# A change to a kernel

A Trainium2 kernel in raw Bass. Each change is traced through the code before it is run; then its result is given, and at the end why.

## The inputs

From the reference program:

~~~python
kernel_name = 'mk_flamingo_gated_d1_seqx_r4_794a13'
~~~

The reference program's inputs, by name, type and shape:

~~~text
x: float32 [2, 1024, 256]
ctx_768: float32 [2, 77, 192]
mask_BxS2_bk0: bool [2, 77]
g_xattn: float32 [1]
g_ffn: float32 [1]
L0_xattn_W_q: float32 [256, 512]
L0_xattn_W_k: float32 [192, 512]
L0_xattn_W_v: float32 [192, 512]
L0_xattn_W_o: float32 [512, 256]
L0_xattn_b_o: float32 [256]
L0_ffn_fast_b: float32 [16, 16]
L0_ffn_w_fc: float32 [1024, 256]
L0_ffn_w_proj: float32 [256, 1024]
L0_ffn_u: float32 [1024, 16]
L0_ffn_v: float32 [16, 256]
L0_ffn_gate: float32 []
~~~

## The kernel

This version passes the check below. Parts that the changes do not touch are left out, as marked.

~~~python
from contextlib import ExitStack
import concourse.bass as bass
from concourse import mybir
ALU = mybir.AluOpType
ACT = mybir.ActivationFunctionType
AX = mybir.AxisListType
F32 = mybir.dt.float32
F32R = mybir.dt.float32r
BF16 = mybir.dt.bfloat16
U8 = mybir.dt.uint8
P = 128
LN_EPS = 1e-5
SCALE_FLOOR = 1e-5
MASKED = -3.38e38
def block_kernel(nc, x, context, mask, g_xattn, g_ffn, w_q, w_k, w_v, w_o, b_o, fast_b, w_fc, w_proj,
                 u, v, gate, out):
    B, SEQ, D = x.shape
    J, C = context.shape[1:]
    INNER = w_q.shape[1]
    DH = 64
    HEADS = INNER // DH
    HID = w_fc.shape[0]
    RANK = u.shape[1]
    TT = 4
    TOK = TT * P
    NS = B * SEQ // TOK
    SPB = SEQ // TOK
    GROUPS = 4
    GP = P // GROUPS
    KD = D // P
    KI = INNER // P
    KH = HID // P
    HJ = HEADS * J
    HALF = HJ // 2
    BJ = B * J
    KC = (HJ + P - 1) // P
    CH = C // 2
    LASTROWS = HJ - (KC - 1) * P
    ATTN_SCALE = DH ** -0.5
    RING = 4
    ctx = ExitStack()
    with ctx:
        def sb(name, shape, dt=F32):
            return ctx.enter_context(nc.sbuf_tensor(name, shape, dt))
        def sem(name):
            return ctx.enter_context(nc.semaphore(name))
        with ExitStack() as passing:
            def early(name, shape, dt=F32):
                return passing.enter_context(nc.sbuf_tensor(name, shape, dt))
# ... lines 50 to 56 left out
        pT_hi = sb("pT_hi", [P, KC, TOK], F32R)
        pT_lo = sb("pT_lo", [P, KC, TOK], F32R)
# ... lines 59 to 74 left out
        x_sb = sb("x_sb", [P, NS, TT, D])
# ... lines 76 to 82 left out
        ident = sb("ident", [P, P])
# ... lines 84 to 107 left out
        xn = sb("xn", [P, TT, D])
# ... lines 109 to 111 left out
        moments1 = sb("moments1", [P, TT, 2])
        var1 = sb("var1", [P, TT])
        rstd1 = sb("rstd1", [P, TT])
# ... lines 115 to 122 left out
        probs = sb("probs", [P, TT, HJ])
        ps_s = ctx.enter_context(nc.psum_tensor("ps_s", [P, 2, 512], F32))
        ps_t = ctx.enter_context(nc.psum_tensor("ps_t", [P, 2, 512], F32))
        ps_h = ctx.enter_context(nc.psum_tensor("ps_h", [P, 2, 512], F32))
        ps_o = ctx.enter_context(nc.psum_tensor("ps_o", [P, 2, 512], F32))
# ... lines 128 to 137 left out
        a_filled, a_hi_done, a_lo_done, vo_filled, vo_hi_done, vo_lo_done = map(
            sem, ("a_filled", "a_hi_done", "a_lo_done", "vo_filled", "vo_hi_done", "vo_lo_done"))
# ... lines 140 to 148 left out
        ln1_stats, ln1_moments, ln1_var, ln1_rstd, shift1_done, xn_ready = map(
            sem, ("ln1_stats", "ln1_moments", "ln1_var", "ln1_rstd", "shift1_done", "xn_ready"))
        ln2_stats, ln2_moments, ln2_var, ln2_rstd, x2n_ready = map(
            sem, ("ln2_stats", "ln2_moments", "ln2_var", "ln2_rstd", "x2n_ready"))
        t_filled, t_hi_done, t_lo_done = map(sem, ("t_filled", "t_hi_done", "t_lo_done"))
        s_filled, max_done, shifted, exp_done, sum_done, inv_done, p_ready, p_last_ready = map(
            sem, ("s_filled", "max_done", "shifted", "exp_done", "sum_done", "inv_done", "p_ready", "p_last_ready"))
        o_filled, x2_done = map(sem, ("o_filled", "x2_done"))
        h_filled, relu_done, square_done, act_square_done, square_even_done, square_odd_done, r2_hi_done, r2_lo_done = map(
            sem, ("h_filled", "relu_done", "square_done", "act_square_done", "square_even_done", "square_odd_done", "r2_hi_done", "r2_lo_done"))
        y_filled, y_scaled_done, y_added, y_last_added = map(
            sem, ("y_filled", "y_scaled_done", "y_added", "y_last_added"))
        x_dram = x.rearrange("b (s p t) d -> (b s) p (t d)", p=P, t=TT)
        out_dram = out.rearrange("b (s p t) d -> (b s) p (t d)", p=P, t=TT)
        PER_S = KC + 2 * KD
        def probs_fill(i, c):
            return KD + PER_S * i + c
        def ln1_fill(i, k):
            return KD + PER_S * i + KC + k
        def ln2_fill(i, k, last):
            return KD + PER_S * i + KC + k + (0 if last else KD)
        LN2_PARTS = (slice(0, TT - 1), slice(TT - 1, TT))
        A_BANKS = (7, 0, 1, 4, 5, 6, 7, 0)
        VO_BANKS = (2, 3, 4, 5, 3)
        SCORES0 = (ps_s, ps_o, ps_s, ps_o)
        POOL_SQUARES = (0, 1, 2, 4, 5, 6)
        ACT_SQUARES = (3, 7)
        def squares_before(f, m):
            return len(POOL_SQUARES) * f + POOL_SQUARES.index(m)
        def batch(i):
            return i // SPB
        ATTN_BANKS = (1, 1, 0, 1)
        FFN_BANKS = (0, 0, 1, 0)
        LAST_BANKS = (0, 1, 0, 1)
        block = ctx.enter_context(nc.Block())
        @block.sync
        def _(sp):
# ... lines 186 to 188 left out
            sp.dma_start(wq_sb[:], w_q.rearrange("(k p) n -> p k n", p=P)).then_inc(wq_in, 16)
            sp.dma_start(x_sb[:, 0].rearrange("p t d -> p (t d)"), x_dram[0]).then_inc(x_in[0], 16)
            sp.dma_start(wv_sb[:], w_v.rearrange("(k p) n -> p k n", p=CH)).then_inc(wv_in, 16)
            sp.dma_start(mask_row[:], mask.rearrange("(a b) j -> a b j", a=1)).then_inc(mask_in, 16)
# ... lines 193 to 203 left out
            for s in range(1, NS):
                sp.dma_start(x_sb[:, s].rearrange("p t d -> p (t d)"), x_dram[s]).then_inc(x_in[s], 16)
            with sp.Fori(0, NS - 1) as s:
                sp.wait_ge(y_added, TT * s + TT)
                sp.dma_start(out_dram[s], x_sb[:, s].rearrange("p t d -> p (t d)")).then_inc(out_stored, 16)
            for t in range(TT):
                sp.wait_ge(y_last_added, t + 1)
                sp.dma_start(out_dram[NS - 1, :, t * D:(t + 1) * D], x_sb[:, NS - 1, t]).then_inc(out_stored, 16)
            sp.wait_ge(out_stored, 16 * (NS - 1 + TT))
        @block.gpsimd
        def _(pool):
            pool.memset(ctx_sb[:], 0.0).then_inc(pads_ready, 1)
            pool.memset(ident[:], 0.0).then_inc(consts_ready, 1)
            pool.wait_ge(consts_ready, 1)
            pool.affine_select(out=ident[:], in_=ident[:], compare_op=ALU.not_equal, fill=1.0, base=0,
# ... lines 219 to 230 left out
            def rstd1_step(i):
                pool.wait_ge(ln1_var, i + 1)
                pool.tensor_tensor(rstd1[:], var1[:], minus_half[:], ALU.pow).then_inc(ln1_rstd, 1)
            def rstd2_step(i, part):
                pool.wait_ge(ln2_var, 2 * i + part + 1)
                tiles = LN2_PARTS[part]
                pool.tensor_tensor(rstd2[:, tiles], var2[:, tiles], minus_half[:, tiles], ALU.pow).then_inc(ln2_rstd, 1)
            def normalise(i, t):
                pool.wait_ge(inv_done, TT * i + t + 1)
                p3 = probs[:, t].rearrange("p (h j) -> p h j", h=HEADS)
                pool.tensor_tensor(p3, p3, inv_sum[:, t].unsqueeze(2).to_broadcast([P, HEADS, J]),
                                   ALU.mult).then_inc(p_ready, 1)
            def square_step(f, m, head=False):
                pool.wait_ge(relu_done, KH * f + m + 1)
                if not (head and m < RING):
                    pool.wait_ge(r2_lo_done, KH * f + m - RING + 1)
                pool.tensor_tensor(square[:, m % RING], relu[:, m % RING], relu[:, m % RING],
                                   ALU.mult).then_inc(square_done, 1)
            def add_step(f, t):
                pool.wait_ge(y_scaled_done, TT * f + t + 1)
                pool.tensor_tensor(x_sb[:, f, t], y_scaled[:, t % 2], x_sb[:, f, t], ALU.add).then_inc(y_added, 1)
            rstd1_step(0)
            pool.wait_ge(mask_in, 16)
# ... lines 254 to 258 left out
            def below1_step(t):
                pool.wait_ge(scale1_done, 3)
                pool.tensor_scalar(below1[:, t], wfc_sb[:, t], scale1[:, t, 2:3], None, ALU.is_lt).then_inc(below1_done, 1)
            def below2_step(k):
                pool.wait_ge(scale2_done, 2)
                pool.tensor_scalar(below2[:, k], wproj_sb[:, k], scale2[:, k, 2:3], None, ALU.is_lt).then_inc(below2_done, 1)
            for t in range(5):
                below1_step(t)
            normalise(0, 0)
            for t in range(5, KH):
                below1_step(t)
            normalise(0, 1)
            below2_step(0)
            normalise(0, 2)
            rstd1_step(1)
            below2_step(1)
            rstd2_step(0, 0)
            rstd2_step(0, 1)
            def both(i, last=False, head=False):
                f = i - 1
                square_step(f, 0, head)
                square_step(f, 1, head)
                normalise(i, 0)
                square_step(f, 2, head)
                normalise(i, 1)
                square_step(f, 4)
                normalise(i, 2)
                square_step(f, 5)
                square_step(f, 6)
                if not last:
                    rstd1_step(i + 1)
                add_step(f, 0)
                rstd2_step(i, 0)
                rstd2_step(i, 1)
                for t in range(1, TT):
                    add_step(f, t)
# ... lines 295 to 304 left out
        def _(act):
            def split_hi(f, k, to):
                act.wait_ge(t_filled, f + 1)
                act.activation(to, k, ACT.Identity).then_inc(t_hi_done, 1)
            def split_ln(fill, to):
                for k in range(KD):
                    split_hi(fill(k), ps_t[:, (1 + k) % 2], to[:, k])
            def split_probs(i, c):
                split_hi(probs_fill(i, c), ps_t[:, c % 2], pT_hi[:, c])
            def exp_heads(t):
                act.wait_ge(max_done, t + 1)
                for h in range(HEADS):
                    half, g = divmod(h, HEADS // 2)
                    last = act.activation(probs[:, t, h * J:(h + 1) * J], SCORES0[t][:, half, g * J:(g + 1) * J], ACT.Exp,
                                          bias=neg_max[:, t, h:h + 1], accum_out=row_sum[:, t, h:h + 1])
                last.then_inc(exp_done, 1)
            def exp_step(i, t):
                act.wait_ge(shifted, TT * (i - 1) + t + 1)
                act.activation(probs[:, t], probs[:, t], ACT.Exp).then_inc(exp_done, 1)
            def relu_step(f, m, head=False):
                act.wait_ge(h_filled, KH * f + m + 1)
                if m - RING in POOL_SQUARES:
                    act.wait_ge(square_done, squares_before(f, m - RING) + 1)
                elif m < RING and m + RING in POOL_SQUARES and not head:
                    act.wait_ge(square_done, squares_before(f - 1, m + RING) + 1)
                act.activation(relu[:, m % RING], ps_h[:, m % 2], ACT.Relu, scale=scale1[:, m, 0:1]).then_inc(relu_done, 1)
            def normalise_xn(i):
                act.wait_ge(shift1_done, i)
                for t in range(TT):
                    last = act.activation(xn[:, t], x_sb[:, i, t], ACT.Identity, bias=shift1[:, t:t + 1],
                                          scale=rstd1[:, t:t + 1])
                last.then_inc(xn_ready, 1)
            def z_hi(f):
                act.wait_ge(z_filled, f + 1)
                act.activation(z[:], ps_h[:, 1], ACT.Identity).then_inc(z_hi_done, 1)
            def square_full(f, m, head=False):
                act.wait_ge(relu_done, KH * f + m + 1)
                if not (head and m < RING):
                    act.wait_ge(r2_lo_done, KH * f + m - RING + 1)
                act.activation(square[:, m % RING], relu[:, m % RING], ACT.Square).then_inc(act_square_done, 1)
            def square_hi(f, m):
                act.wait_ge(relu_done, KH * f + m + 1)
                act.activation(r2_hi[:, m], relu[:, m % RING], ACT.Square).then_inc(r2_hi_done, 1)
# ... lines 348 to 387 left out
            def vo_step(n):
                act.wait_ge(vo_filled, n + 1)
                act.activation(vo_hi[:, 2 * n:2 * n + 2], banks[VO_BANKS[n]].rearrange("p (k d) -> p k d", k=2),
                               ACT.Identity, scale=tanh_g[:, 0:1]).then_inc(vo_hi_done, 1)
# ... lines 392 to 405 left out
            for n in range(2):
                act.wait_ge(uT_filled, n + 1)
                act.activation(uT[:, 4 * n:4 * n + 4], banks[4 + n].rearrange("p (t n) -> p t n", t=4),
                               ACT.Identity).then_inc(uT_hi_done, 1)
            split_probs(0, 2)
            split_probs(0, 3)
            act.wait_ge(bvT_filled, 1)
            act.activation(bvT[:], banks[1][:, 0:KD * P].rearrange("p (k n) -> p k n", k=KD),
                           ACT.Identity).then_inc(bvT_hi_done, 1)
            split_probs(0, 4)
            for k in range(KD):
                act.wait_ge(w1T_filled, k + 1)
                act.activation(w1T[:, k], banks[k].bitcast(BF16).rearrange("p (t n) -> p t n", t=KH),
                               ACT.Identity).then_inc(w1T_ready, 1)
            for n in range(2):
                act.wait_ge(w2T_filled, n + 1)
                act.activation(w2T[:, 4 * n:4 * n + 4], ps_h[:, n].bitcast(BF16).rearrange("p (t d) -> p t d", t=4),
                               ACT.Identity).then_inc(w2T_ready, 1)
            normalise_xn(1)
            split_ln(lambda k: ln1_fill(0, k), xnT_hi)
            split_ln(lambda k: ln2_fill(0, k, False), x2nT_hi)
            def both(i, last=False, head=False):
                f = i - 1
                z_hi(f)
                exp_step(i, 0)
                relu_step(f, 0, head)
                square_hi(f, 0)
                exp_step(i, 1)
                relu_step(f, 1, head)
                square_hi(f, 1)
                relu_step(f, 2, head)
                square_hi(f, 2)
                exp_step(i, 2)
                relu_step(f, 3, head)
                square_hi(f, 3)
                square_full(f, 3, head)
                relu_step(f, 4)
                square_hi(f, 4)
                relu_step(f, 5)
                exp_step(i, 3)
                square_hi(f, 5)
                relu_step(f, 6)
                square_hi(f, 6)
                relu_step(f, 7)
                split_probs(i, 0)
                split_probs(i, 1)
                square_hi(f, 7)
                square_full(f, 7)
                split_probs(i, 2)
                split_probs(i, 3)
                split_probs(i, 4)
                if not last:
                    normalise_xn(i + 1)
                    split_ln(lambda k: ln1_fill(i, k), xnT_hi)
                split_ln(lambda k: ln2_fill(i, k, last), x2nT_hi)
            both(1, head=True)
            with act.Fori(2, NS - 1) as i:
# ... lines 463 to 471 left out
        def _(dve):
            def settled():
                dve.wait_ge(ident_ready, 1)
            def ln1_stats_step(i, t):
                settled()
                dve.bn_stats(stats1[:, t], x_sb[:, i, t]).then_inc(ln1_stats, 1)
            def ln1_moments_step(i):
                dve.wait_ge(ln1_stats, TT * i + TT)
                settled()
                for t in range(TT):
                    last = dve.bn_aggr(moments1[:, t], stats1[:, t])
                last.then_inc(ln1_moments, 1)
                dve.wait_ge(ln1_moments, i + 1)
                dve.tensor_scalar(var1[:], moments1[:, :, 1], LN_EPS, None, ALU.add).then_inc(ln1_var, 1)
            def shift1_step(i):
                dve.wait_ge(ln1_rstd, i + 1)
                settled()
                dve.scalar_tensor_tensor(out=shift1[:], in0=moments1[:, :, 0], scalar=-1.0, in1=rstd1[:],
                                         op0=ALU.mult, op1=ALU.mult).then_inc(shift1_done, 1)
            def ln1_normalise():
                dve.wait_ge(ln1_rstd, 1)
                for t in range(TT):
                    last = dve.tensor_scalar(xn[:, t], x_sb[:, 0, t], moments1[:, t, 0:1], rstd1[:, t:t + 1],
                                             ALU.subtract, ALU.mult)
                last.then_inc(xn_ready, 1)
            def residual(i, t):
                dve.wait_ge(o_filled, TT * i + t + 1)
                dve.tensor_tensor(x_sb[:, i, t], ps_o[:, ATTN_BANKS[t], 0:D], x_sb[:, i, t], ALU.add).then_inc(x2_done, 1)
                dve.wait_ge(x2_done, TT * i + t + 1)
                settled()
                dve.bn_stats(stats2[:, t], x_sb[:, i, t]).then_inc(ln2_stats, 1)
                dve.wait_ge(ln2_stats, TT * i + t + 1)
                settled()
                dve.bn_aggr(moments2[:, t], stats2[:, t]).then_inc(ln2_moments, 1)
            def ln2_var_step(i, part):
                tiles = LN2_PARTS[part]
                dve.wait_ge(ln2_moments, TT * i + tiles.stop)
                dve.tensor_scalar(var2[:, tiles], moments2[:, tiles, 1], LN_EPS, None, ALU.add).then_inc(ln2_var, 1)
            def ln2_normalise(i, part):
                dve.wait_ge(ln2_rstd, 2 * i + part + 1)
                for t in range(LN2_PARTS[part].start, LN2_PARTS[part].stop):
                    last = dve.tensor_scalar(x2n[:, t], x_sb[:, i, t], moments2[:, t, 0:1], rstd2[:, t:t + 1],
                                             ALU.subtract, ALU.mult)
                last.then_inc(x2n_ready, 1)
            def split_lo(f, ps, hi, lo):
                dve.wait_ge(t_hi_done, f + 1)
                dve.tensor_tensor(lo, ps, hi.bitcast(F32), ALU.subtract).then_inc(t_lo_done, 1)
            def split_probs(i, c):
                split_lo(probs_fill(i, c), ps_t[:, c % 2], pT_hi[:, c], pT_lo[:, c])
            def split_xn(i, k):
                split_lo(ln1_fill(i, k), ps_t[:, (1 + k) % 2], xnT_hi[:, k], xnT_lo[:, k])
            def split_x2n(i, k, last=False):
                split_lo(ln2_fill(i, k, last), ps_t[:, (1 + k) % 2], x2nT_hi[:, k], x2nT_lo[:, k])
            heads4 = ps_s[:, :, 0:HALF].rearrange("p b (h j) -> p b h j", h=HEADS // 2)
            def shift_step(i, t):
                dve.wait_ge(s_filled, TT * i + t + 1)
                dve.tensor_reduce(neg_max[:, t], heads4, AX.X, ALU.max, negate=True).then_inc(max_done, 1)
                dve.wait_ge(max_done, TT * i + t + 1)
                shift = neg_max[:, t].rearrange("p (b h) -> p b h", b=2).unsqueeze(3).to_broadcast([P, 2, HEADS // 2, J])
                dve.tensor_tensor(probs[:, t].rearrange("p (b h j) -> p b h j", b=2, h=HEADS // 2), heads4, shift,
                                  ALU.add).then_inc(shifted, 1)
            def sum_step(i, t):
                dve.wait_ge(exp_done, TT * i + t + 1)
                dve.tensor_reduce(row_sum[:, t], probs[:, t].rearrange("p (h j) -> p h j", h=HEADS), AX.X,
                                  ALU.add).then_inc(sum_done, 1)
                dve.wait_ge(sum_done, TT * (i - 1) + t + 1)
                dve.reciprocal(inv_sum[:, t], row_sum[:, t]).then_inc(inv_done, 1)
            def normalise_last(i):
                dve.wait_ge(inv_done, TT * i + TT)
                p3 = probs[:, TT - 1].rearrange("p (h j) -> p h j", h=HEADS)
                dve.tensor_tensor(p3, p3, inv_sum[:, TT - 1].unsqueeze(2).to_broadcast([P, HEADS, J]),
                                  ALU.mult).then_inc(p_last_ready, 1)
            def z_lo(f):
                dve.wait_ge(z_hi_done, f + 1)
                rows = slice(2 * GP, 3 * GP)
                dve.tensor_tensor(z[rows], ps_h[rows, 1], z[rows].bitcast(F32), ALU.subtract).then_inc(z_ready, 1)
            def split_square(f, m):
                if m in POOL_SQUARES:
                    dve.wait_ge(square_done, squares_before(f, m) + 1)
                else:
                    dve.wait_ge(act_square_done, len(ACT_SQUARES) * f + ACT_SQUARES.index(m) + 1)
                dve.wait_ge(r2_hi_done, KH * f + m + 1)
                dve.tensor_tensor(r2_lo[:, m], square[:, m % RING], r2_hi[:, m].bitcast(F32),
                                  ALU.subtract).then_inc(r2_lo_done, 1)
            def y_step(f, t, head=False):
                dve.wait_ge(y_filled, TT * f + t + 1)
                if not (head and t < 2):
                    dve.wait_ge(y_added, TT * f + t - 1)
                dve.tensor_tensor(y_scaled[:, t % 2], ps_o[:, FFN_BANKS[t], 0:D], col_scale[:],
                                  ALU.mult).then_inc(y_scaled_done, 1)
            dve.wait_ge(x_in[0], 16)
            for t in range(TT):
                ln1_stats_step(0, t)
            ln1_moments_step(0)
            ln1_normalise()
            dve.tensor_copy(ident_bf[:], ident[:]).then_inc(ident_bf_ready, 1)
            dve.tensor_copy(select[:], ident[0:RANK, 0:GP].unsqueeze(1).to_broadcast([RANK, GROUPS, GP])).then_inc(select_ready, 1)
            for n in range(KD * KI):
                c, m = divmod(n, KD)
                dve.wait_ge(a_hi_done, n + 1)
                view = [a[:, m, :, 2 * c * J:2 * (c + 1) * J].rearrange("p b (h j) -> p h b j", h=2) for a in (a_lo, a_hi)]
                dve.tensor_tensor(view[0], banks[A_BANKS[n]][:, 0:2 * BJ].rearrange("p (h b j) -> p h b j", h=2, b=B),
                                  view[1].bitcast(F32), ALU.subtract).then_inc(a_lo_done, 1)
            for k in range(KD):
                split_lo(k, ps_t[:, (1 + k) % 2], xnT_hi[:, k], xnT_lo[:, k])
            dve.wait_ge(wfc_in, 16)
            dve.tensor_reduce(scale1[:, :, 0], wfc_sb[:], AX.X, ALU.add, apply_absolute_value=True).then_inc(scale1_done, 1)
# ... lines 579 to 583 left out
            def ternary1(t):
                dve.wait_ge(below1_done, t + 1)
                dve.scalar_tensor_tensor(out=tern1[:, t], in0=wfc_sb[:, t], scalar=scale1[:, t, 1:2], in1=below1[:, t],
                                         op0=ALU.is_gt, op1=ALU.subtract).then_inc(tern1_done, 1)
            def max_step(t):
                dve.wait_ge(s_filled, t + 1)
                heads = SCORES0[t][:, :, 0:HALF].rearrange("p b (h j) -> p b h j", h=HEADS // 2)
                dve.tensor_reduce(neg_max[:, t], heads, AX.X, ALU.max, negate=True).then_inc(max_done, 1)
            def inv_step(t):
                dve.wait_ge(exp_done, t + 1)
                dve.reciprocal(inv_sum[:, t], row_sum[:, t]).then_inc(inv_done, 1)
            def vo_step(n):
                dve.wait_ge(vo_hi_done, n + 1)
                dve.scalar_tensor_tensor(out=vo_lo[:, 2 * n:2 * n + 2],
                                         in0=banks[VO_BANKS[n]].rearrange("p (k d) -> p k d", k=2),
                                         scalar=tanh_g[:, 0:1], in1=vo_hi[:, 2 * n:2 * n + 2].bitcast(F32),
                                         op0=ALU.mult, op1=ALU.subtract).then_inc(vo_lo_done, 1)
            max_step(0)
            dve.wait_ge(abs2_done, KD)
# ... lines 603 to 642 left out
            for n in range(2):
                rows = slice(GP, 2 * GP)
                dve.tensor_tensor(uT[rows, 4 * n:4 * n + 4], banks[4 + n][rows].rearrange("p (t n) -> p t n", t=4),
                                  uT[rows, 4 * n:4 * n + 4].bitcast(F32), ALU.subtract).then_inc(uT_ready, 1)
            split_probs(0, 2)
            split_probs(0, 3)
            dve.wait_ge(bvT_hi_done, 1)
            cols = slice(3 * GP, 4 * GP)
            dve.tensor_tensor(bvT[:, :, cols], banks[1][:, 0:KD * P].rearrange("p (k n) -> p k n", k=KD)[:, :, cols],
                              bvT[:, :, cols].bitcast(F32), ALU.subtract).then_inc(bvT_ready, 1)
            split_probs(0, 4)
            for k in range(KD):
                dve.wait_ge(below2_done, k + 1)
                dve.scalar_tensor_tensor(out=tern2[:, k], in0=wproj_sb[:, k], scalar=scale2[:, k, 1:2], in1=below2[:, k],
                                         op0=ALU.is_gt, op1=ALU.subtract).then_inc(tern2_ready, 1)
            for k in range(KD):
                last = dve.tensor_scalar(diag2[:, k], ident[:], scale2[:, k, 0:1], tanh_g[:, 1:2], ALU.mult, ALU.mult)
            last.then_inc(diag2_ready, 1)
            shift1_step(1)
            residual(0, 0)
            residual(0, 1)
            residual(0, 2)
            ln2_var_step(0, 0)
            residual(0, 3)
            ln2_var_step(0, 1)
# ... lines 668 to 675 left out
            def both(i, last=False, head=False):
                f = i - 1
                shift_step(i, 0)
                z_lo(f)
                if not last:
                    ln1_stats_step(i + 1, 0)
                sum_step(i, 0)
                shift_step(i, 1)
                split_square(f, 0)
                sum_step(i, 1)
                shift_step(i, 2)
                split_square(f, 1)
                if not last:
                    ln1_stats_step(i + 1, 1)
                sum_step(i, 2)
                shift_step(i, 3)
                split_square(f, 2)
                split_square(f, 3)
                sum_step(i, 3)
                normalise_last(i)
                split_square(f, 4)
                split_probs(i, 0)
                split_probs(i, 1)
                split_square(f, 5)
                split_probs(i, 2)
                split_probs(i, 3)
                split_square(f, 6)
                split_probs(i, 4)
                split_square(f, 7)
                if not last:
                    ln1_stats_step(i + 1, 2)
                    ln1_stats_step(i + 1, 3)
                    ln1_moments_step(i + 1)
                residual(i, 0)
                y_step(f, 0, head=head)
                residual(i, 1)
                if not last:
                    shift1_step(i + 1)
                residual(i, 2)
                ln2_var_step(i, 0)
                residual(i, 3)
                ln2_var_step(i, 1)
                ln2_normalise(i, 0)
                ln2_normalise(i, 1)
                if not last:
                    split_xn(i, 0)
                    split_xn(i, 1)
                y_step(f, 1, head=head)
                split_x2n(i, 0, last)
                split_x2n(i, 1, last)
                y_step(f, 2)
                y_step(f, 3)
# ... lines 728 to 744 left out
            for t in range(TT):
# ... lines 746 to 749 left out
                dve.wait_ge(y_scaled_done, TT * f + t + 1)
                dve.tensor_tensor(x_sb[:, f, t], y_scaled[:, t % 2], x_sb[:, f, t], ALU.add).then_inc(y_last_added, 1)
        @block.tensor
        def _(pe):
# ... lines 754 to 760 left out
            def project_context(bank, w, c):
                for k in range(2):
                    last = pe.matmul(bank[:, 0:BJ], w[:, k, P * c:P * c + P], ctxT[:, k, :, 0:J],
                                     start=(k == 0), stop=(k == 1))
                return last
            def transpose_ln(src, fill):
                for k in range(KD):
                    if fill(k) is not None:
                        pe.wait_ge(t_lo_done, fill(k) - 1)
                    for t in range(TT):
                        last = pe.transpose(ps_t[:, (1 + k) % 2, P * t:P * t + P], src[:, t, P * k:P * k + P], ident[:])
                    last.then_inc(t_filled, 1)
            def transpose_probs(i, c):
                if c == 0:
                    pe.wait_ge(p_ready, (TT - 1) * (i + 1))
                    pe.wait_ge(p_last_ready, i + 1)
                pe.wait_ge(t_lo_done, probs_fill(i, c) - {0: 0, 1: 2}.get(c, 1))
                rows = P if c < KC - 1 else LASTROWS
                for t in range(TT):
                    last = pe.transpose(ps_t[0:rows, c % 2, P * t:P * t + P], probs[:, t, P * c:P * c + rows], ident[:])
                last.then_inc(t_filled, 1)
            def scores(i, t, first=False, to=ps_s):
                if not first:
                    pe.wait_ge(shifted, TT * (i - 1) + t)
                for half in range(2):
                    cols = slice(HALF * half, HALF * half + HALF)
                    ps = to[:, half, 0:HALF]
                    pe.matmul(ps, ones_bf[:], mask_bias[:, batch(i), cols], start=True, stop=False)
                    for k in range(KD):
                        hi, lo = xnT_hi[:, k, P * t:P * t + P], xnT_lo[:, k, P * t:P * t + P]
                        pe.matmul(ps, hi, a_hi[:, k, batch(i), cols], start=False, stop=False)
                        pe.matmul(ps, hi, a_lo[:, k, batch(i), cols], start=False, stop=False)
                        last = pe.matmul(ps, lo, a_hi[:, k, batch(i), cols], start=False, stop=(k == KD - 1))
                last.then_inc(s_filled, 1)
            def attend(i, t, head=False, ffn=True):
                if t == 0 and head:
                    pe.wait_ge(x2_done, TT)
                elif t == 0 and ffn:
                    pe.wait_ge(y_scaled_done, TT * (i - 2) + 3)
                elif t == 1:
                    pe.wait_ge(x2_done, TT * i + 1)
                elif t == 3:
                    pe.wait_ge(x2_done, TT * i + 2)
                elif t == 2 and ffn:
                    pe.wait_ge(y_scaled_done, TT * (i - 1) + 1)
                ps = ps_o[:, ATTN_BANKS[t], 0:D]
                for c in range(KC):
                    if t == 0:
                        pe.wait_ge(t_lo_done, probs_fill(i, c) + 1)
                    rows = P if c < KC - 1 else LASTROWS
                    hi, lo = pT_hi[0:rows, c, P * t:P * t + P], pT_lo[0:rows, c, P * t:P * t + P]
                    at = batch(i) * KC + c
                    pe.matmul(ps, hi, vo_hi[0:rows, at], start=(c == 0), stop=False)
                    pe.matmul(ps, hi, vo_lo[0:rows, at], start=False, stop=False)
                    last = pe.matmul(ps, lo, vo_hi[0:rows, at], start=False, stop=(c == KC - 1))
                last.then_inc(o_filled, 1)
            def low_rank(f):
                for k, hi in ((0, True), (0, False), (1, False), (1, True)):
                    if hi:
                        last = pe.matmul(ps_h[:, 1], bvT[:, k], x2nT_hi[:, k], start=(k == 0), stop=(k == 1))
                    else:
                        pe.matmul(ps_h[0:3 * GP, 1], bvT[:, k, 0:3 * GP], x2nT_lo[:, k], start=False, stop=False)
                last.then_inc(z_filled, 1)
            def hidden_main(f, m):
                ps = ps_h[:, m % 2]
                for k in range(KD):
                    pe.matmul(ps, w1T[:, k, m], x2nT_hi[:, k], start=(k == 0), stop=False)
                    pe.matmul(ps, w1T[:, k, m], x2nT_lo[:, k], start=False, stop=False)
            def hidden_low(m):
                pe.matmul(ps_h[:, m % 2], uT[:, m], z[:], start=False, stop=True).then_inc(h_filled, 1)
            def hidden(f, m):
                if m == 1:
                    pe.wait_ge(z_ready, f + 1)
                else:
                    pe.wait_ge(relu_done, KH * f + m - 1)
                hidden_main(f, m)
                hidden_low(m)
            def project_out(f, t, head=False, alone=False, tiles=range(KH)):
                if tiles[0] == 0:
                    if head and t == 0:
                        pe.wait_ge(x2_done, 3)
                    elif t == 0:
                        pe.wait_ge(y_scaled_done, TT * f)
                    elif alone:
                        pe.wait_ge(y_scaled_done, TT * f + t - 1)
                    elif t == 3:
                        pe.wait_ge(y_scaled_done, TT * f + 2)
                    else:
                        pe.wait_ge(x2_done, TT * (f + 1) + t + 2)
                ps = ps_o[:, (LAST_BANKS if alone else FFN_BANKS)[t], 0:D]
                for m in tiles:
                    if t == 0:
                        pe.wait_ge(r2_lo_done, KH * f + m + 1)
                    pe.matmul(ps, r2_hi[:, m, P * t:P * t + P], w2T[:, m], start=(m == 0), stop=False)
                    out_mm = pe.matmul(ps, r2_lo[:, m, P * t:P * t + P], w2T[:, m],
                                       start=False, stop=(m == KH - 1))
                if tiles[-1] == KH - 1:
                    out_mm.then_inc(y_filled, 1)
# ... lines 859 to 882 left out
            pe.wait_ge(xn_ready, 1)
            transpose_ln(xn, lambda k: None if k < 2 else k)
            pe.wait_ge(wv_in, 16)
            for n in range(2):
# ... lines 887 to 890 left out
            pe.wait_ge(a_lo_done, KD * KI)
            pe.wait_ge(t_lo_done, KD)
            pe.wait_ge(mask_ready, 1)
            scores(0, 0, first=True)
            def value_out(n):
                if n == 4:
                    pe.wait_ge(vo_lo_done, 2)
                for q in range(2):
                    b, tile = divmod(2 * n + q, KC)
                    ps = banks[VO_BANKS[n]][:, D * q:D * q + D]
                    terms = [(vT[:, b, c, P * (tile - c):P * (tile - c) + P], wo_sb[:, c]) for c in (tile - 1, tile)
                             if 0 <= c < KI]
                    if tile == 0:
                        terms.append((head0_rows[:], bo_row[:]))
                    for at, (lhsT, rhs) in enumerate(terms):
                        last = pe.matmul(ps, lhsT, rhs, start=(at == 0), stop=(at == len(terms) - 1))
                last.then_inc(vo_filled, 1)
            def scores0(t):
                if t >= 2:
                    pe.wait_ge(exp_done, t - 1)
                scores(0, t, first=True, to=SCORES0[t])
            pe.wait_ge(v_ready, 2)
            pe.wait_ge(wo_in, 16)
            pe.wait_ge(bo_in, 16)
            value_out(0)
            scores0(1)
            value_out(1)
            scores0(2)
            value_out(2)
            scores0(3)
            value_out(3)
            value_out(4)
            pe.wait_ge(select_ready, 1)
            pe.wait_ge(lowrank_in, 48)
            pe.wait_ge(exp_done, 3)
            pe.matmul(banks[0][0:RANK, 0:P], fb_sb[:], select[:].rearrange("r g n -> r (g n)"),
                      start=True, stop=True).then_inc(fbT_filled, 1)
            transpose_probs(0, 0)
            pe.wait_ge(vo_lo_done, 5)
            transpose_probs(0, 1)
            pe.wait_ge(u_ready, 1)
            for n in range(2):
                for q in range(4):
                    last = pe.transpose(banks[4 + n][:, P * q:P * q + P], u_groups[:, 4 * n + q], ident[:])
                last.then_inc(uT_filled, 1)
            pe.wait_ge(fbT_ready, 1)
            for k in range(KD):
                last = pe.matmul(banks[1][:, P * k:P * k + P], v_sb[:, P * k:P * k + P], fbT[:], start=True, stop=True)
# ... lines 939 to 976 left out
            def both(i, last=False, head=False):
                f = i - 1
                pe.wait_ge(t_lo_done, ln1_fill(f, KD - 1) + 1)
                scores(i, 0, first=head)
                pe.wait_ge(t_lo_done, ln2_fill(f, KD - 1, False) + 1)
                if not head:
                    pe.wait_ge(relu_done, KH * f)
                low_rank(f)
                hidden_main(f, 0)
                scores(i, 1)
                pe.wait_ge(z_ready, f + 1)
                hidden_low(0)
                hidden(f, 1)
                hidden(f, 2)
                scores(i, 2)
                hidden(f, 3)
                hidden(f, 4)
                scores(i, 3)
                hidden(f, 5)
                hidden(f, 6)
                hidden(f, 7)
                project_out(f, 0, head, tiles=range(0, 4))
                transpose_probs(i, 0)
                transpose_probs(i, 1)
                project_out(f, 0, tiles=range(4, 6))
                transpose_probs(i, 2)
                transpose_probs(i, 3)
                transpose_probs(i, 4)
                attend(i, 0, head)
                project_out(f, 0, tiles=range(6, KH))
                attend(i, 1)
                attend(i, 2)
                attend(i, 3)
                if not last:
                    pe.wait_ge(xn_ready, i + 2)
                    transpose_ln(xn, lambda k: ln1_fill(i, k))
                project_out(f, 1)
                pe.wait_ge(x2n_ready, 2 * i + 2)
                transpose_ln(x2n, lambda k: ln2_fill(i, k, last))
                project_out(f, 2)
                project_out(f, 3)
            both(1, head=True)
            with pe.Fori(2, NS - 1) as i:
                both(i)
            both(NS - 1, last=True)
            pe.wait_ge(t_lo_done, ln2_fill(NS - 1, KD - 1, True) + 1)
            pe.wait_ge(relu_done, KH * (NS - 1))
            low_rank(NS - 1)
# ... lines 1025 to 1035 left out
_INS = ['x', 'ctx_768', 'mask_BxS2_bk0', 'g_xattn', 'g_ffn', 'L0_xattn_W_q', 'L0_xattn_W_k', 'L0_xattn_W_v',
        'L0_xattn_W_o', 'L0_xattn_b_o', 'L0_ffn_fast_b', 'L0_ffn_w_fc', 'L0_ffn_w_proj', 'L0_ffn_u', 'L0_ffn_v',
        'L0_ffn_gate']
def kernel(**inputs):
# ... lines 1040 to 1045 left out
    for name in _INS:
# ... lines 1047 to 1050 left out
        args.append(nc.dram_tensor(f"in_{name}_dram", a.shape, _mybir.dt.from_np(a.dtype), kind="ExternalInput").ap())
    shape = inputs['x'].shape
    args.append(nc.dram_tensor("out_0_dram", shape, _mybir.dt.float32, kind="ExternalOutput").ap())
# ... lines 1054 to 1057 left out
~~~

## The check

Each version is built for the chip and then run in the instruction-level simulator with its race detector on. The run must end, and the outputs must be finite and agree with the reference within bounds. A version can fail by a data race, a semaphore race, a deadlock, NaN or inf, wrong values, a read of memory that it has not written, or a refusal by the build. The simulator fills memory that was never written with NaN and refuses most reads of bytes that still belong to an earlier tile.

## Change 1, to the kernel above

~~~diff
--- before.py
+++ after.py
@@ -161,15 +161,20 @@
         x_dram = x.rearrange("b (s p t) d -> (b s) p (t d)", p=P, t=TT)
         out_dram = out.rearrange("b (s p t) d -> (b s) p (t d)", p=P, t=TT)
         PER_S = KC + 2 * KD
+        assert KC == TT + 1
         def probs_fill(i, c):
             return KD + PER_S * i + c
         def ln1_fill(i, k):
             return KD + PER_S * i + KC + k
         def ln2_fill(i, k, last):
             return KD + PER_S * i + KC + k + (0 if last else KD)
+        def probs_views(c, to):
+            if c < TT:
+                return ps_t[:, c % 2].rearrange("p (k n) -> p k n", k=KC - 1), to[:, 0:KC - 1, P * c:P * c + P]
+            return ps_t[0:LASTROWS, c % 2], to[0:LASTROWS, c]
         LN2_PARTS = (slice(0, TT - 1), slice(TT - 1, TT))
         A_BANKS = (7, 0, 1, 4, 5, 6, 7, 0)
-        VO_BANKS = (2, 3, 4, 5, 3)
+        VO_BANKS = (2, 3, 4, 5, 4)
         SCORES0 = (ps_s, ps_o, ps_s, ps_o)
         POOL_SQUARES = (0, 1, 2, 4, 5, 6)
         ACT_SQUARES = (3, 7)
@@ -276,13 +281,13 @@
             rstd2_step(0, 1)
             def both(i, last=False, head=False):
                 f = i - 1
+                normalise(i, 0)
                 square_step(f, 0, head)
                 square_step(f, 1, head)
-                normalise(i, 0)
+                normalise(i, 1)
                 square_step(f, 2, head)
-                normalise(i, 1)
+                normalise(i, 2)
                 square_step(f, 4)
-                normalise(i, 2)
                 square_step(f, 5)
                 square_step(f, 6)
                 if not last:
@@ -310,7 +315,7 @@
                 for k in range(KD):
                     split_hi(fill(k), ps_t[:, (1 + k) % 2], to[:, k])
             def split_probs(i, c):
-                split_hi(probs_fill(i, c), ps_t[:, c % 2], pT_hi[:, c])
+                split_hi(probs_fill(i, c), *probs_views(c, pT_hi))
             def exp_heads(t):
                 act.wait_ge(max_done, t + 1)
                 for h in range(HEADS):
@@ -329,7 +334,7 @@
                     act.wait_ge(square_done, squares_before(f - 1, m + RING) + 1)
                 act.activation(relu[:, m % RING], ps_h[:, m % 2], ACT.Relu, scale=scale1[:, m, 0:1]).then_inc(relu_done, 1)
             def normalise_xn(i):
-                act.wait_ge(shift1_done, i)
+                act.wait_ge(shift1_done, i - 1)
                 for t in range(TT):
                     last = act.activation(xn[:, t], x_sb[:, i, t], ACT.Identity, bias=shift1[:, t:t + 1],
                                           scale=rstd1[:, t:t + 1])
@@ -421,7 +426,6 @@
                 act.wait_ge(w2T_filled, n + 1)
                 act.activation(w2T[:, 4 * n:4 * n + 4], ps_h[:, n].bitcast(BF16).rearrange("p (t d) -> p t d", t=4),
                                ACT.Identity).then_inc(w2T_ready, 1)
-            normalise_xn(1)
             split_ln(lambda k: ln1_fill(0, k), xnT_hi)
             split_ln(lambda k: ln2_fill(0, k, False), x2nT_hi)
             def both(i, last=False, head=False):
@@ -433,27 +437,27 @@
                 exp_step(i, 1)
                 relu_step(f, 1, head)
                 square_hi(f, 1)
+                split_probs(i, 0)
                 relu_step(f, 2, head)
+                exp_step(i, 2)
                 square_hi(f, 2)
-                exp_step(i, 2)
                 relu_step(f, 3, head)
                 square_hi(f, 3)
                 square_full(f, 3, head)
+                split_probs(i, 1)
                 relu_step(f, 4)
+                exp_step(i, 3)
                 square_hi(f, 4)
                 relu_step(f, 5)
-                exp_step(i, 3)
                 square_hi(f, 5)
                 relu_step(f, 6)
+                split_probs(i, 2)
                 square_hi(f, 6)
                 relu_step(f, 7)
-                split_probs(i, 0)
-                split_probs(i, 1)
+                split_probs(i, 3)
                 square_hi(f, 7)
+                split_probs(i, 4)
                 square_full(f, 7)
-                split_probs(i, 2)
-                split_probs(i, 3)
-                split_probs(i, 4)
                 if not last:
                     normalise_xn(i + 1)
                     split_ln(lambda k: ln1_fill(i, k), xnT_hi)
@@ -488,10 +492,10 @@
                 settled()
                 dve.scalar_tensor_tensor(out=shift1[:], in0=moments1[:, :, 0], scalar=-1.0, in1=rstd1[:],
                                          op0=ALU.mult, op1=ALU.mult).then_inc(shift1_done, 1)
-            def ln1_normalise():
-                dve.wait_ge(ln1_rstd, 1)
+            def ln1_normalise(i):
+                dve.wait_ge(ln1_rstd, i + 1)
                 for t in range(TT):
-                    last = dve.tensor_scalar(xn[:, t], x_sb[:, 0, t], moments1[:, t, 0:1], rstd1[:, t:t + 1],
+                    last = dve.tensor_scalar(xn[:, t], x_sb[:, i, t], moments1[:, t, 0:1], rstd1[:, t:t + 1],
                                              ALU.subtract, ALU.mult)
                 last.then_inc(xn_ready, 1)
             def residual(i, t):
@@ -517,7 +521,8 @@
                 dve.wait_ge(t_hi_done, f + 1)
                 dve.tensor_tensor(lo, ps, hi.bitcast(F32), ALU.subtract).then_inc(t_lo_done, 1)
             def split_probs(i, c):
-                split_lo(probs_fill(i, c), ps_t[:, c % 2], pT_hi[:, c], pT_lo[:, c])
+                ps, hi = probs_views(c, pT_hi)
+                split_lo(probs_fill(i, c), ps, hi, probs_views(c, pT_lo)[1])
             def split_xn(i, k):
                 split_lo(ln1_fill(i, k), ps_t[:, (1 + k) % 2], xnT_hi[:, k], xnT_lo[:, k])
             def split_x2n(i, k, last=False):
@@ -563,7 +568,7 @@
             for t in range(TT):
                 ln1_stats_step(0, t)
             ln1_moments_step(0)
-            ln1_normalise()
+            ln1_normalise(0)
             dve.tensor_copy(ident_bf[:], ident[:]).then_inc(ident_bf_ready, 1)
             dve.tensor_copy(select[:], ident[0:RANK, 0:GP].unsqueeze(1).to_broadcast([RANK, GROUPS, GP])).then_inc(select_ready, 1)
             for n in range(KD * KI):
@@ -658,7 +663,7 @@
             for k in range(KD):
                 last = dve.tensor_scalar(diag2[:, k], ident[:], scale2[:, k, 0:1], tanh_g[:, 1:2], ALU.mult, ALU.mult)
             last.then_inc(diag2_ready, 1)
-            shift1_step(1)
+            ln1_normalise(1)
             residual(0, 0)
             residual(0, 1)
             residual(0, 2)
@@ -684,28 +689,29 @@
                 split_square(f, 0)
                 sum_step(i, 1)
                 shift_step(i, 2)
+                split_probs(i, 0)
                 split_square(f, 1)
+                sum_step(i, 2)
                 if not last:
                     ln1_stats_step(i + 1, 1)
-                sum_step(i, 2)
                 shift_step(i, 3)
+                split_probs(i, 1)
                 split_square(f, 2)
-                split_square(f, 3)
                 sum_step(i, 3)
                 normalise_last(i)
+                split_square(f, 3)
+                split_probs(i, 2)
                 split_square(f, 4)
-                split_probs(i, 0)
-                split_probs(i, 1)
-                split_square(f, 5)
-                split_probs(i, 2)
                 split_probs(i, 3)
-                split_square(f, 6)
-                split_probs(i, 4)
-                split_square(f, 7)
                 if not last:
                     ln1_stats_step(i + 1, 2)
                     ln1_stats_step(i + 1, 3)
+                split_probs(i, 4)
+                split_square(f, 5)
+                split_square(f, 6)
+                if not last:
                     ln1_moments_step(i + 1)
+                split_square(f, 7)
                 residual(i, 0)
                 y_step(f, 0, head=head)
                 residual(i, 1)
@@ -771,13 +777,16 @@
                         last = pe.transpose(ps_t[:, (1 + k) % 2, P * t:P * t + P], src[:, t, P * k:P * k + P], ident[:])
                     last.then_inc(t_filled, 1)
             def transpose_probs(i, c):
-                if c == 0:
-                    pe.wait_ge(p_ready, (TT - 1) * (i + 1))
+                if c < TT - 1:
+                    pe.wait_ge(p_ready, (TT - 1) * i + c + 1)
+                elif c == TT - 1:
                     pe.wait_ge(p_last_ready, i + 1)
                 pe.wait_ge(t_lo_done, probs_fill(i, c) - {0: 0, 1: 2}.get(c, 1))
-                rows = P if c < KC - 1 else LASTROWS
-                for t in range(TT):
-                    last = pe.transpose(ps_t[0:rows, c % 2, P * t:P * t + P], probs[:, t, P * c:P * c + rows], ident[:])
+                for n in range(TT):
+                    t, chunk = (c, n) if c < TT else (n, KC - 1)
+                    rows = P if c < TT else LASTROWS
+                    last = pe.transpose(ps_t[0:rows, c % 2, P * n:P * n + P], probs[:, t, P * chunk:P * chunk + rows],
+                                        ident[:])
                 last.then_inc(t_filled, 1)
             def scores(i, t, first=False, to=ps_s):
                 if not first:
@@ -804,8 +813,9 @@
                 elif t == 2 and ffn:
                     pe.wait_ge(y_scaled_done, TT * (i - 1) + 1)
                 ps = ps_o[:, ATTN_BANKS[t], 0:D]
+                pe.wait_ge(t_lo_done, probs_fill(i, t) + 1)
                 for c in range(KC):
-                    if t == 0:
+                    if t == 0 and c == KC - 1:
                         pe.wait_ge(t_lo_done, probs_fill(i, c) + 1)
                     rows = P if c < KC - 1 else LASTROWS
                     hi, lo = pT_hi[0:rows, c, P * t:P * t + P], pT_lo[0:rows, c, P * t:P * t + P]
@@ -894,7 +904,7 @@
             scores(0, 0, first=True)
             def value_out(n):
                 if n == 4:
-                    pe.wait_ge(vo_lo_done, 2)
+                    pe.wait_ge(vo_lo_done, 3)
                 for q in range(2):
                     b, tile = divmod(2 * n + q, KC)
                     ps = banks[VO_BANKS[n]][:, D * q:D * q + D]
@@ -919,16 +929,17 @@
             value_out(2)
             scores0(3)
             value_out(3)
+            pe.wait_ge(vo_lo_done, 2)
+            transpose_probs(0, 0)
             value_out(4)
             pe.wait_ge(select_ready, 1)
             pe.wait_ge(lowrank_in, 48)
             pe.wait_ge(exp_done, 3)
             pe.matmul(banks[0][0:RANK, 0:P], fb_sb[:], select[:].rearrange("r g n -> r (g n)"),
                       start=True, stop=True).then_inc(fbT_filled, 1)
-            transpose_probs(0, 0)
-            pe.wait_ge(vo_lo_done, 5)
             transpose_probs(0, 1)
             pe.wait_ge(u_ready, 1)
+            pe.wait_ge(vo_lo_done, 5)
             for n in range(2):
                 for q in range(4):
                     last = pe.transpose(banks[4 + n][:, P * q:P * q + P], u_groups[:, 4 * n + q], ident[:])
@@ -987,23 +998,22 @@
                 pe.wait_ge(z_ready, f + 1)
                 hidden_low(0)
                 hidden(f, 1)
+                scores(i, 2)
+                transpose_probs(i, 0)
                 hidden(f, 2)
-                scores(i, 2)
                 hidden(f, 3)
+                scores(i, 3)
+                transpose_probs(i, 1)
                 hidden(f, 4)
-                scores(i, 3)
                 hidden(f, 5)
                 hidden(f, 6)
+                transpose_probs(i, 2)
                 hidden(f, 7)
+                transpose_probs(i, 3)
                 project_out(f, 0, head, tiles=range(0, 4))
-                transpose_probs(i, 0)
-                transpose_probs(i, 1)
-                project_out(f, 0, tiles=range(4, 6))
-                transpose_probs(i, 2)
-                transpose_probs(i, 3)
                 transpose_probs(i, 4)
                 attend(i, 0, head)
-                project_out(f, 0, tiles=range(6, KH))
+                project_out(f, 0, tiles=range(4, KH))
                 attend(i, 1)
                 attend(i, 2)
                 attend(i, 3)
~~~

### Trace

1. Hunks in order.
 - Helpers: `assert KC == TT + 1`, `probs_views`, and `VO_BANKS[4]` from bank 3 to bank 4.
 - Pool `both`: each `normalise(i, t)` is issued earlier among the squares.
 - ACT: `split_probs` uses the views. `normalise_xn` waits for `shift1_done` at `i - 1`. `normalise_xn(1)` is removed and `both` is reordered.
 - DVE: `ln1_normalise(i)` takes an index, and `ln1_normalise(1)` replaces `shift1_step(1)`. `split_probs` uses the views and `both` is reordered.
 - PE: `transpose_probs` fills per token tile with new `p_ready`/`p_last_ready` waits. `attend` has new `t_lo_done` waits. `value_out(4)` waits for 3. In the prologue `transpose_probs(0, 0)` precedes `value_out(4)`. `both` is reordered.

2. Sizes. `A_BANKS` has 8 entries and `KD * KI` indexes it. KI = 4 makes INNER 512 and HEADS 8, with KD = 2, D = 256, KH = 8. TT = 4. `VO_BANKS` has 5 entries for two tiles each, and `batch(i) * KC + c` indexes them, so B = 2 and KC = 5 fit. The assert holds on these numbers. PER_S = 9, and HJ lies in 513..640.

3. Do the new fills put the same values in pT? For c = 0..3 PE writes `ps_t[0:128, c % 2, P * n ...]` from `probs[:, c, P * n : P * n + 128]`, n = 0..3, so 512 columns of one 2 KiB bank. The view splits 512 into [4, 128] and targets `to[:, 0:4, P * c : P * c + P]`, which is chunk n at tokens of tile c. For c = 4, four tiles of chunk 4 land in LASTROWS rows, with target `to[0:LASTROWS, 4]`. `attend` reads `pT_hi[0:rows, c, P * t ...]`, with rows = LASTROWS for the last chunk. Every read element is written. ACT and DVE may read PSUM and write SBUF, and all operands start at partition 0.

4. Are the probabilities normalised when read? Fill c < 3 waits for p_ready at 3i + c + 1, and Pool emits t = 0, 1, 2 in order. Fill 3 waits for `p_last_ready` at i + 1. Fill 4 reads all tiles but follows fill 3 on PE, whose waits have passed. That closes it.

5. Is a ps_t bank refilled too early? Fill (i,0), bank 0, needs the preceding k = 1 fill: the wait is the full 2 + 9i. Fill (i,1), bank 1, needs the preceding k = 0 fill: idx - 2 covers it. Fill 2 waits for idx - 1, which is fill 0's lo done. Fills 3 and 4 work the same way, and the lo split itself waits for hi.

6. Could pT(i) overwrite what `attend(i - 1)` still reads? ACT waits for `t_filled` from a transpose behind all `attend(i - 1, *)` on PE. The Trainium skill's TensorE page says that matmuls complete in program order, so the reads are over. In `attend(i, 0)`, chunks 0..3 need fill 0 only (`probs_fill(i, t) + 1`) and chunk 4 waits for fill 4. Later t wait for their own fill.

7. Prologue banks. `transpose_probs(0, 0)` needs t_lo_done 2, p_ready 1 and vo_lo_done 2. If `banks` lists s, t, h, o in order (its line is left out), ps_t is banks 2 and 3, held by value_out(0) and (1). Both are drained at vo_lo_done 2. value_out(4) goes to bank 4 after vo_lo_done 3, which is n = 2's drain. Bank 3 is free for `transpose_probs(0, 1)`. The uT transposes into banks 4 and 5 still follow vo_lo_done 5.

8. Can the prologue lock? PE holds value_out(4) until p_ready 1. Pool needs inv_done 1 and scale1_done 3. `inv_step(0)` stands in left-out lines 603 to 642, as do the vo steps. A lock would come if `inv_step(0)` stood behind `vo_step(4)` there. Nothing printed shows that, so it stays a risk.

9. `ln1_normalise(1)`. It writes xn. Earlier readers are PE's first transposes, which DVE has passed through `t_hi_done`. rstd1 is covered by ln1_rstd 2, waited for at the same place as before. moments1 was waited for inside `ln1_moments_step`. xn_ready goes 1, 2 by DVE, then 3 by ACT's `normalise_xn(2)`, which follows t_filled of transposes of the second xn, so the increments are ordered. Pool's next rstd1 write waits for ln1_var 3, later on DVE.

10. `shift1_done`. The first increment now comes from `shift1_step(2)` in `both(1)`. `normalise_xn(2)` waits for 1, and `normalise_xn(i + 1)` waits for i, which is exactly that step's count. It matches at i = NS - 2 too.

11. Deadlock in `both(1)`, f = 0. PE issues scores 0, low_rank, hidden_main 0. DVE does shift 0; ACT z_hi, exp 0; DVE z_lo, sum 0; Pool normalise 0. PE issues scores 1, hidden 0 and 1, scores 2 (shifted 2), fill 0 (p_ready 4). ACT has relu 0, sqhi 0, exp 1, relu 1, sqhi 1, split 0. DVE has shift 1, square 0, sum 1, shift 2, split 0, square 1. No wait points forward: Pool's square 0 and 1 follow only normalise 0.

12. Continuing, hidden 2 and 3 need relu_done 1 and 2. ACT exp 2 has shifted 3. scores 3 needs shifted 3. Fill 1 needs p_ready 5, from sum 1. ACT relu 3, square_full 3 and split 1 feed DVE shift 3, split 1, square 2. relu 4 needs square_done 1; exp 3 needs shifted 4. hidden 4, 5, 6 need relu_done 3, 4, 5. Fill 2 needs p_ready 6 and split 0. hidden 7 needs relu_done 6. Fill 3 needs `p_last_ready` 2, set after sum 3.

13. `project_out` tiles 0..3 need r2_lo_done 1..4. DVE's square 3 precedes split 2, and square_full 3 was issued by ACT before split 1. Fill 4 needs split 2 only. ACT's split 4 then releases, and square_full 7 needs r2_lo_done 4. DVE square 7 comes last, so the move of square_full 7 behind split 4 is harmless. `project_out` tiles 4..7 need 5..8, and DVE reaches those without `attend`. For the middle trip i = 2, f = 1, the ring waits are 8f - 3 and up, all from the previous trip. The last trip drops only stats, rstd1 and ln1 work.

14. Ring and order counters. r2_lo runs 0..7, squares 0, 1, 2, 4, 5, 6, act squares 3, 7, and r2_hi 0..7, unchanged. Moving `ln1_moments_step(i + 1)` behind square 6 is safe, because Pool's square 6 precedes `rstd1_step`.

15. Does pT share bytes with the `early` tensors? Lines 50 to 56 are left out. Fill 0 now writes chunks 0..3, and its PE trigger comes before value_out(4) and before Pool's below1 5..7. A late reader of an early tensor would race. The printed lines do not show which tensors are early.

16. Weighing: the printed waits close every new ordering. The riskiest new access is ACT's first write to `pT_hi`, against earlier readers of shared space and the moved prologue fill. Its PSUM side is closed by `pe.wait_ge(vo_lo_done, 2)`, and its SBUF side rests on unseen lines. The forecast is a pass, with a data race as the main alternative.

Verdict before the run: it passes the check (chance of passing: 80 in 100).

### Result

The version passed the check.

## Why change 1 passed

A near version failed with a data race:

~~~text
PsumBankConflict: PSUM bank conflict (core 0): PE WRITE(ps_t) and the earlier DVE READ(ps_t) both use PSUM bank 2, partitions 0-31, and nothing orders them: the earlier instruction is DVE instruction #41 and engine PE is only synchronized with DVE instructions through #40.
[cut]
~~~

From that version to this one:

~~~diff
--- before.py
+++ after.py
@@ -930,4 +930,5 @@
             scores0(3)
             value_out(3)
+            pe.wait_ge(vo_lo_done, 2)
             transpose_probs(0, 0)
             value_out(4)
~~~

The place most easily broken is the prologue, where `transpose_probs(0, 0)` now runs before `value_out(4)`. Fill 0 writes `ps_t[:, 0]`. The message calls this bank 2, which is also `VO_BANKS[0]`, where `value_out(0)` left sums for ACT and DVE to drain.

In the kernel before the change, PE passed `pe.wait_ge(vo_lo_done, 2)` inside `value_out(4)` before fill 0. The change moves `value_out(4)` behind fill 0 and raises its wait to 3, so fill 0 needs a wait of its own. The added `pe.wait_ge(vo_lo_done, 2)` supplies it: count 1 ends DVE's read of bank 2, and count 2 ends that of bank 3, which fill 1 uses.

The near version differs only in lacking that line. Fill 0's own waits, `p_ready` 1 and `t_lo_done` 2, then left PE synchronized with DVE only through #40, while #41 read bank 2. #41 is likely `vo_step(0)`; the message names no source line and the DVE calls around it are left out.

The deciding rule is in the message: a PE write and a DVE read of one bank and the same partitions must be ordered. The Trainium skill's PSUM page agrees and calls such an overlap a hardware error on the chip.

The trace in hindsight. The forecast was right. Step 7 decided it: banks 2 and 3 are drained at `vo_lo_done` 2, and bank 4 at 3. It rested on a guess at the left-out `banks` order, which the message confirms for ps_t bank 2.

Step 12 is false in "feed DVE shift 3": `shift_step` waits for `s_filled` and `max_done`, so for i = 1, t = 3 it needs `s_filled` 8, from PE's `scores(i, 3)`, and nothing from ACT's relu 3, `square_full` 3 or split 1. The same list is false for DVE square 2: `split_square(f, 2)` waits for `square_done` 3 from Pool and `r2_hi_done` 3 from ACT's `square_hi` 2.

Step 13 is false in "all from the previous trip": that holds for m = 0..3, while squares 4 to 7 wait for `r2_lo_done` 8f + 1 to 8f + 4, which come from the same trip. DVE reaches those splits first, so the order still holds.

Steps 8 and 15 left doubts on left-out lines: a prologue lock through `inv_step(0)`, and pT sharing bytes with `early` tensors. The pass settles both for the checker; neither was run on a chip.

To carry over. When a PSUM fill is moved ahead of another instruction on its queue, check whether that instruction's wait was what protected the fill's bank, and recount the semaphore value that ends the last read of that bank.
